# A change to a kernel

A Trainium2 kernel in raw Bass. Each change is traced through the code before it is run; then its result is given, and at the end why.

## The inputs

From the reference program:

~~~python
kernel_name = 'mk_prb_d2_jaxref_r8_d0c187'
~~~

The reference program's inputs, by name, type and shape:

~~~text
L0_attn_x: float32 [2, 1024, 128]
L0_attn_Wq: float32 [128, 128]
L0_attn_Wk: float32 [128, 128]
L0_attn_Wv: float32 [128, 128]
L0_attn_gate_W: float32 [128, 128]
L0_attn_gate_b: float32 [128]
L0_attn_p_W: float32 [128, 128]
L0_attn_p_b: float32 [128]
L0_attn_clock_W: float32 [128, 1]
L0_attn_clock_b: float32 [1]
L0_attn_out_W: float32 [128, 128]
L0_attn_out_b: float32 [128]
L0_attn_ln1_g: float32 [128]
L0_attn_ln1_b: float32 [128]
L0_attn_ln2_g: float32 [128]
L0_attn_ln2_b: float32 [128]
L0_attn_mlp_W1: float32 [128, 512]
L0_attn_mlp_b1: float32 [512]
L0_attn_mlp_W2: float32 [512, 128]
L0_attn_mlp_b2: float32 [128]
L0_ffn_w1_w: float32 [512, 128]
L0_ffn_w1_s: float32 [512]
L0_ffn_w2_w: float32 [512, 128]
L0_ffn_w2_s: float32 [512]
L0_ffn_h1_w: float32 [512, 512]
L0_ffn_h1_s: float32 [512]
L0_ffn_h2_w: float32 [512, 512]
L0_ffn_h2_s: float32 [512]
L0_ffn_w3_w: float32 [128, 512]
L0_ffn_w3_s: float32 [128]
L1_attn_conv_w: float32 [128, 1, 3, 3]
L1_attn_pe_w: float32 [128, 128]
L1_attn_qkv_w: float32 [384, 128]
L1_attn_out_w: float32 [128, 128]
L1_ffn_Wq: float32 [128, 128]
L1_ffn_Wk: float32 [128, 128]
L1_ffn_Wv: float32 [128, 128]
L1_ffn_Wo: float32 [128, 128]
L1_ffn_bo: float32 [128]
L1_ffn_Wr: float32 [128, 8]
L1_ffn_We1: float32 [8, 128, 512]
L1_ffn_be1: float32 [8, 512]
L1_ffn_We2: float32 [8, 512, 128]
L1_ffn_be2: float32 [8, 128]
L1_ffn_ln1_g: float32 [128]
L1_ffn_ln1_b: float32 [128]
L1_ffn_ln2_g: float32 [128]
L1_ffn_ln2_b: float32 [128]
~~~

## The kernel

This version passes the check below. Parts that the changes do not touch are left out, as marked.

~~~python
from contextlib import ExitStack
import math
import numpy as np
import concourse.bass as bass
from concourse import mybir
ALU = mybir.AluOpType
ACT = mybir.ActivationFunctionType
AX = mybir.AxisListType
F32 = mybir.dt.float32
BF16 = mybir.dt.bfloat16
P = 128
D = 128
BATCH, SEQ = 2, 1024
# ... lines 14 to 23 left out
KT = SEQ // P
# ... lines 25 to 30 left out
EARLY_PAIRS = ((0, 2), (6,))
# ... lines 32 to 100 left out
def build(nc, t, out):
    ctx = ExitStack()
    with ctx:
# ... lines 104 to 107 left out
        ps = ctx.enter_context(nc.psum_tensor("ps", [P, 8, 512], F32))
# ... lines 109 to 175 left out
        S = {n: sem(n) for n in (
# ... lines 177 to 182 left out
            "l_var l_sd l_n l_t_psum l_t_kept lq_ready hi_kept parts_kept lv_ready lv_kept conv_done pe_ready "
# ... lines 184 to 186 left out
        att = [{n: sem(f"{n}{a}") for n in (
            "peak_scores_ready peak_bank_free scores_ready probs_done av_steps out_kept m_split_ready "
            "va_ready rows_zeroed slots_ready out_back early_scores_ready early_bank_free").split()} for a in range(2)]
        for a in range(2):
            att[a]["out_stored"] = [sem(f"out_stored{a}_{n}") for n in range(2)]
            att[a]["qk_loaded"] = [sem(f"qk_loaded{a}_{n}") for n in range(SLOTS)]
            att[a]["m_loaded"] = [sem(f"m_loaded{a}_{n}") for n in range(SLOTS)]
# ... lines 194 to 199 left out
        for A in att:
# ... lines 201 to 228 left out
        def _(dve):
# ... lines 230 to 419 left out
            def convolution(i):
# ... lines 421 to 426 left out
                v.scalar_tensor_tensor(out=y3(0, SEQ - 1), in0=x3(1, SEQ), scalar=col("conv", 2),
                                       in1=y3(0, SEQ - 1), op0=ALU.mult, op1=ALU.add).then_inc(S["conv_done"], 1)
# ... lines 429 to 438 left out
            def split_maxima(a, neg, rest, part):
# ... lines 440 to 443 left out
                v.tensor_copy(part(2), rest).then_inc(att[a]["m_split_ready"], 1)
            def early_maxima(a, i, s, k):
                A, b = att[a], EARLY_PAIRS[a][k % len(EARLY_PAIRS[a])]
# ... lines 447 to 449 left out
                v.tensor_reduce(maxima[:, bass.ds(i * 16 + s * KT + k, 1)], pair, AX.X, ALU.max,
                                negate=True).then_inc(A["early_bank_free"], 1)
                if s and k == KT - 1:
                    dve.wait_ge(A["early_bank_free"], len(EARLY_PAIRS[a]) + 17 * i + 16)
# ... lines 454 to 457 left out
                    v.tensor_copy(m_t[:, :, :].rearrange("p c q -> p (c q)")[:, bass.ds(i * P, P)],
                                  ps[0:PARTS * 16, EARLY_PAIRS[a][0], 0:P // 2].bitcast(BF16)).then_inc(
                        A["early_bank_free"], 1)
            def heads_out(a, b):
                dve.wait_ge(att[a]["out_back"], 64 * (b + 1))
# ... lines 463 to 473 left out
            def attention(a):
                A = att[a]
# ... lines 476 to 508 left out
            with dve.Fori(0, BATCH) as i:
                link.enter(i, 4)
                for s in range(2):
                    n, at = 2 * i + s, blk(i, s)
                    dve.wait_ge(S["pe_ready"], n + 1)
                    dve.wait_ge(S["conv_done"], BATCH)
# ... lines 515 to 616 left out
        def _(pe):
# ... lines 618 to 735 left out
                    groups = MLP_GROUPS[qt]
                    if groups:
                        mlp_group(*groups[0])
                    pe.wait_ge(S["p_ready"], KT * i + qt + 1)
                    pe.wait_ge(S["p_t_kept"], FREE + KT * i + qt)
                    if qt == 0:
                        pe.wait_ge(S["x2_kept"], FREE + 2 * i)
                    for kt in range(qt + 1):
                        ins = nc.tensor.transpose(ps[:, 2 + kt // 4, (kt % 4) * P:(kt % 4 + 1) * P],
                                                  probs[:, qt % 2, kt * P:(kt + 1) * P], ident)
                    ins.then_inc(S["p_t_psum"], 1)
                    if groups:
                        mlp_group(*groups[1])
                    pe.wait_ge(S["p_t_kept"], FREE + KT * i + qt + 1)
                    if qt >= 2:
                        pe.wait_ge(S["av_kept"], FREE + KT * i + qt - 1)
                    for kt in range(qt + 1):
                        ins = mm(ps[:, (4, 7)[qt % 2], 0:P], v_s[:, kt * P:(kt + 1) * P],
                                 probs_t[:, kt * P:(kt + 1) * P], start=kt == 0, stop=kt == qt)
                    ins.then_inc(S["av_ready"], 1)
                pe.wait_ge(S["av_kept"], FREE + KT * i + KT)
                for s in range(2):
                    for j in range(BT):
                        t0 = (s * BT + j) * P
                        ins = mm(ps[:, 2 + s, j * P:(j + 1) * P], ao_t[:, t0:t0 + P], w0[:, W0["out"]:W0["out"] + D],
                                 start=True, stop=True)
                    ins.then_inc(S["x2_ready"], 1)
            pe.wait_ge(S["y_done"], FREE + BLOCKS)
            pe.wait_ge(S["exp_done"], FREE + KT * BATCH)
            pe.wait_ge(S["p_t_kept"], FREE + KT * BATCH)
            def turn_4(i):
                for s, bank in enumerate((0, 7)):
                    pe.wait_ge(S["m_n"], 2 * i + s + 1)
                    pe.wait_ge(S["m_t_kept"], FREE + 2 * i)
                    turn(bank, lambda j: stage[:, s, j * P:(j + 1) * P]).then_inc(S["m_t_psum"], 1)
            def first_4(i):
                for s in range(2):
                    pe.wait_ge(S["m_t_kept"], FREE + 2 * i + s + 1)
                    for fc in range(FC):
                        if i or s:
                            pe.wait_ge(S["m1_done"], FREE + 8 * i + 4 * s - 4 + fc + 1)
                        at = W0["m1"] + fc * P
                        mm(ps[:, 1 + fc, :], w0[:, at:at + P], stage_t[:, s, :], start=True, stop=True).then_inc(
                            S["m1_ready"], 1)
            def second_4(i):
                for s in range(2):
                    pe.wait_ge(S["m1_done"], FREE + 8 * i + 4 * s + 4)
                    pe.wait_ge(S["m2_kept"], FREE + 2 * i)
                    for j in range(BT):
                        for fc in range(FC):
                            at = W0["m2"] + fc * D
                            ins = mm(ps[:, 5 + s, j * P:(j + 1) * P],
                                     (h0, h1)[s][:, fc * BLK + j * P:fc * BLK + (j + 1) * P],
                                     w0[:, at:at + D], start=fc == 0, stop=fc == FC - 1)
                    ins.then_inc(S["m2_ready"], 1)
            turn_4(0)
            first_4(0)
            turn_4(1)
            second_4(0)
            first_4(1)
            second_4(1)
            pe.wait_ge(landed["w1"], 16 * NDMA["w1"])
            pe.wait_ge(S["m_t_kept"], FREE + BLOCKS)
            pe.wait_ge(S["m1_done"], FREE + FC * BLOCKS)
            wcol = lambda name, n=P: w1[:, W1[name]:W1[name] + n]
            for i in range(BATCH):
                for s, bank in enumerate((0, 7)):
                    pe.wait_ge(S["l_n"], 2 * i + s + 1)
                    pe.wait_ge(S["l_t_kept"], FREE + 2 * i)
                    turn(bank, lambda j: stage[:, s, j * P:(j + 1) * P]).then_inc(S["l_t_psum"], 1)
                for s in range(2):
                    n = 2 * i + s
                    pe.wait_ge(S["l_t_kept"], FREE + n + 1)
                    pe.wait_ge(S["parts_kept"], FREE + 4 * i)
                    for m, w in enumerate(("q", "k")):
                        mm(ps[:, 1 + 2 * s + m, :], wcol(w), stage_t[:, s, :], start=True, stop=True).then_inc(
                            S["lq_ready"], 1)
                    pe.wait_ge(S["lv_kept"], FREE + 2 * i)
                    pe.wait_ge(S["m2_kept"], FREE + BLOCKS)
                    for j in range(BT):
# ... lines 816 to 828 stand in the diff
                ins.then_inc(att[a]["early_scores_ready"], 1)
                if s and k == KT - 1:
                    wait_apart(pe, att[a]["m_split_ready"], i + 1)
                    wait_apart(pe, att[a]["early_bank_free"], 17 * i + 17)
                    nc.tensor.transpose(ps[0:PARTS * 16, EARLY_PAIRS[a][0], 0:P // 2].bitcast(BF16),
                                        m_split[:, 0].rearrange("p a k -> p (a k)"), ident_b[:, :]).then_inc(
                        att[a]["early_scores_ready"], 1)
# ... lines 836 to 849 stand in the diff
                        for h in range(4):
# ... lines 851 to 859 stand in the diff
                items = Count()
                def peaks(i, c, k):
                    sl = slot[c % SLOTS]
                    if k == 0:
                        use = i + c // SLOTS
                        pe.wait_ge(A["qk_loaded"][c % SLOTS], 64 * (use + 1))
                        pe.wait_ge(A["rows_zeroed"], SLOTS * i + c + 1)
                    b = 2 * (items.n % 2)
                    pe.wait_ge(A["peak_bank_free"], items.next())
                    h, qt = k // KT, k % KT
                    for f in range(2):
                        at = h * SEQ + f * 512
                        ins = mm(ps[:, b + f, :], sl[:, 0, h * SEQ + qt * P:h * SEQ + (qt + 1) * P],
                                 sl[:, 1, at:at + 512], start=True, stop=True)
                    ins.then_inc(A["peak_scores_ready"], 1)
                def turn_maxima(i, c):
                    b = 2 * (items.n % 2)
                    wait_apart(pe, A["m_split_ready"], SLOTS * i + c + 1)
                    wait_apart(pe, A["peak_bank_free"], items.next())
                    nc.tensor.transpose(ps[0:PARTS * 16, b, 0:P // 2].bitcast(BF16),
                                        m_split[:, c % 2].rearrange("p a k -> p (a k)"), ident_b[:, :]).then_inc(
                        A["peak_scores_ready"], 1)
                def scores(i, c, s, tiles):
                    sl = slot[c % SLOTS]
                    if s == 0 and 0 in tiles:
                        pe.wait_ge(A["m_loaded"][c % SLOTS], 16 * (i + c // SLOTS + 1))
                    for q in tiles:
                        tile = 32 * c + 4 * s + q
                        pe.wait_ge(A["probs_done"], 32 * SLOTS * i + tile + 1 - (2 if q % 2 else 4) + CREDIT)
                        h, half = q // 2, q % 2
                        mm(ps[:, SCORE_BANK[q], :], sl[:, 1, h * SEQ + s * P:h * SEQ + (s + 1) * P],
                           sl[:, 0, h * SEQ + half * 512:h * SEQ + (half + 1) * 512],
                           start=True, stop=True).then_inc(A["scores_ready"], 1)
                def sums(i, c, s):
                    if s == 0:
                        pe.wait_ge(A["va_ready"], SLOTS * i + c + 1)
                        pe.wait_ge(A["out_kept"], FREE + SLOTS * i + c)
                    pe.wait_ge(A["probs_done"], 32 * SLOTS * i + 32 * c + 4 * s + 4 + CREDIT)
                    vals = values(a, c)
                    for q in range(4):
                        h = q // 2
                        ins = mm(ps[32 * q:32 * q + 32, 7, :], vals[:, (h * KT + s) * 32:(h * KT + s + 1) * 32],
                                 probabilities(a, s)[:, q * 512:(q + 1) * 512], start=s == 0, stop=s == KT - 1)
                    ins.then_inc(A["av_steps"], 1)
                def unit(i, c, left, beside=None):
                    plan = peak_plan(left)
                    for s in range(1, KT + 1):
                        def step(tiles):
                            if s < KT:
                                scores(i, c, s, tiles)
                            elif left:
                                scores(i, c + 1, 0, tiles)
                        def for_maxima(items_):
                            for ahead, k in items_:
                                if k is None:
                                    turn_maxima(i, c + ahead)
                                else:
                                    peaks(i, c + ahead, k)
                        step((0, 1))
                        for_maxima(plan[s][:1])
                        step((2,))
                        if a == 0 and left >= 2:
                            for_maxima(plan[s][1:2])
                            step((3,))
                            sums(i, c, s - 1)
                            for_maxima(plan[s][2:])
                        else:
                            sums(i, c, s - 1)
                            step((3,))
                            for_maxima(plan[s][1:])
                        if beside:
                            beside(s)
                peaks(0, 2, 0)
                peaks(0, 2, 1)
                scores(0, 0, 0, range(4))
                with pe.Fori(0, UNITS // SLOTS - 1) as i:
                    items.enter(i, 17 * SLOTS)
                    for c in range(SLOTS):
                        unit(i, c, 3)
                    items.leave(UNITS // SLOTS - 1)
# ... lines 940 to 953 left out
            pe.wait_ge(att[0]["early_bank_free"], len(EARLY_PAIRS[0]) + 2 * 17)
# ... lines 955 to 966 left out
            def batch_0_of_first(c, s, last_peak):
                if (c, s) == (2, 4):
                    pe.wait_ge(att[0]["peak_bank_free"], last_peak)
# ... lines 970 to 972 left out
            def batch_0_of_second(c, s, last_peak):
                if (c, s) == (2, 6):
                    pe.wait_ge(att[1]["peak_bank_free"], last_peak)
# ... lines 976 to 983 left out
            pe.wait_ge(att[1]["rows_zeroed"], SLOTS)
            for n in range(2):
                pe.wait_ge(att[1]["qk_loaded"][n], 64)
# ... lines 987 to 989 left out
            with pe.Fori(0, BATCH) as i:
                for s in range(2):
# ... lines 992 to 1009 left out
                    for e in range(EXP):
                        if e + 1 < EXP:
                            up(e + 1)
                        if e == 0:
                            pe.wait_ge(S["gb_ready"], n + 1)
                            pe.wait_ge(att[1]["early_bank_free"], 17 * i + KT * s + 1)
# ... lines 1016 to 1019 left out
                        else:
                            if e == 1:
                                pe.wait_ge(S["gt_kept"], 2 * n + 2)
                            early_peaks(1, i, s, e - 1)
# ... lines 1024 to 1030 left out
                    early_peaks(1, i, s, EXP - 1)
            pe.wait_ge(S["up_done"], FREE + 4 * EXP * BLOCKS)
            pe.wait_ge(S["down_kept"], FREE + EXP * BLOCKS)
            pe.wait_ge(att[1]["early_bank_free"], len(EARLY_PAIRS[1]) + 2 * 17)
# ... lines 1035 to 1037 left out
        def _(act):
# ... lines 1039 to 1199 left out
            def attention(a):
                A = att[a]
# ... lines 1202 to 1260 left out
        def _(pool):
# ... lines 1262 to 1265 left out
            for a in range(2):
                pool.sem_inc(att[a]["early_bank_free"], len(EARLY_PAIRS[a]))
# ... lines 1268 to 1272 left out
            def attention(a):
                A = att[a]
# ... lines 1275 to 1313 left out
                if a == 0:
                    pool.wait_ge(S["conv_done"], BATCH)
# ... lines 1316 to 1329 left out
            pool.wait_ge(att[0]["av_steps"], KT * UNITS + PCREDIT)
            attention(1)
        @block.sync
        def _(sp):
# ... lines 1334 to 1351 left out
            with sp.Fori(0, BATCH) as i:
                for s in range(2):
                    for m, (dram, parts, runs) in enumerate(((qs_dram, q_parts, Q_RUNS), (ks_dram, k_parts, K_RUNS))):
                        sp.wait_ge(S["parts_kept"], FREE + 2 * (2 * i + s) + m + 1)
                        for first, count, part in runs:
                            dst = dram[first:first + count, bass.ds(i, 1), :, s * BLK:(s + 1) * BLK].rearrange(
# ... lines 1358 to 1363 left out
            def attention(a):
                A = att[a]
# ... lines 1366 to 1371 left out
                def fetch(i, c):
                    for m in range(2):
                        for h in range(2):
                            sp.dma_start(slot[c % SLOTS][0:n_rows, m, h * SEQ:(h + 1) * SEQ],
                                         one_of(heads[m], i * SLOTS + c)[h]).then_inc(A["qk_loaded"][c % SLOTS], 16)
# ... lines 1377 to 1383 left out
                def maxima(c, early=False):
                    if early:
                        sp.wait_ge(A["early_bank_free"], len(EARLY_PAIRS[a]) + 17)
# ... lines 1387 to 1477 left out
~~~

## The check

Each version is built for the chip and then run in the instruction-level simulator with its race detector on. The run must end, and the outputs must be finite and agree with the reference within bounds. A version can fail by a data race, a semaphore race, a deadlock, NaN or inf, wrong values, a read of memory that it has not written, or a refusal by the build. The simulator fills memory that was never written with NaN and refuses most reads of bytes that still belong to an earlier tile.

## Change 1, to the kernel above

~~~diff
--- before.py
+++ after.py
@@ -816,13 +816,13 @@
                         ins = mm(ps[:, 5 + s, j * P:(j + 1) * P], stage_t[:, s, j * P:(j + 1) * P], wcol("v"),
                                  start=True, stop=True)
                     ins.then_inc(S["lv_ready"], 1)
-            pe.wait_ge(S["conv_done"], BATCH)
             pe.wait_ge(S["l_t_kept"], FREE + BLOCKS)
             pe.wait_ge(S["parts_kept"], FREE + 2 * BLOCKS)
             pe.wait_ge(S["lv_kept"], FREE + BLOCKS)
             def early_peaks(a, i, s, k):
                 b = EARLY_PAIRS[a][k % len(EARLY_PAIRS[a])]
-                pe.wait_ge(att[a]["early_bank_free"], 17 * i + KT * s + k + 1)
+                first = len(EARLY_PAIRS[a]) if s == k == 0 else 1
+                pe.wait_ge(att[a]["early_bank_free"], 17 * i + KT * s + k + first)
                 for f in range(2):
                     ins = mm(ps[:, b + f, :], slots[:, bass.ds(i * (4 * SEQ) + s * SEQ + k * P, P)],
                              slots[:, bass.ds(i * (4 * SEQ) + (2 + s) * SEQ + f * 512, 512)], start=True, stop=True)
@@ -836,14 +836,19 @@
             with pe.Fori(0, BATCH) as i:
                 for s in range(2):
                     n = 2 * i + s
+                    pe.wait_ge(S["conv_done"], i + 1)
                     pe.wait_ge(S["bv_kept"], FREE + 2 * n)
                     mm(ps[:, 4, :], wcol("pe"), y_t[:, blk(i, s)], start=True, stop=True).then_inc(S["pe_ready"], 1)
+                    for m in range(2):
+                        pe.wait_ge(att[0]["qk_loaded"][m], 64)
+                        early_peaks(0, i, s, m)
                     pe.wait_ge(S["xs_kept"], FREE + n + 1)
                     for m in range(2):
                         pe.wait_ge(S["bq_kept"], FREE + 2 * n)
                         at = W1["qkv"] + m * P
                         mm(ps[:, 5 + m, :].rearrange("p (h t) -> p h t", h=8), w1[:, at:at + P], xs[:, :, 0, :],
                            start=True, stop=True).then_inc(S["bq_ready"], 1)
+                        early_peaks(0, i, s, 2 + m)
                     for g in range(2):
                         pe.wait_ge(S["bv_kept"], FREE + 2 * n)
                         at = W1["qkv"] + 2 * P
@@ -851,9 +856,8 @@
                             ins = mm(ps[:, (7, 4)[g], h * D:(h + 1) * D], xs[:, 4 * g + h, :, :].rearrange(
                                 "p c t -> p (c t)"), w1[:, at:at + P], start=True, stop=True)
                         ins.then_inc(S["bv_ready"], 1)
-                    for m in range(2):
-                        pe.wait_ge(att[0]["qk_loaded"][m], 64)
-                    for k in range(KT):
+                        early_peaks(0, i, s, 4 + g)
+                    for k in range(6, KT):
                         early_peaks(0, i, s, k)
             def attention(a):
                 A = att[a]
~~~

### Trace

1. Hunks in order.
   - PE loses `pe.wait_ge(S["conv_done"], BATCH)` ahead of its loop.
   - `early_peaks` gains `first`, which raises the `early_bank_free` threshold only at s == k == 0.
   - Inside the loop, `pe.wait_ge(S["conv_done"], i + 1)` appears before the matmul on `y_t`.
   - Of the sixteen `early_peaks(0, …)` calls of a batch, twelve move. k = 0, 1 come before `xs_kept`, k = 2, 3 each after one of the two bq matmuls, k = 4, 5 each after one of the bv groups, and k = 6, 7 stay at the end. The `qk_loaded` waits move with k = 0, 1.
   - Places touched: banks 0–3 (pairs 0 and 2), `slots`, and neighbouring banks 4–7.

2. Is y_t ready under the weaker wait? The only printed increment is one per `convolution(i)`, on its last instruction, and the full count is BATCH = 2. Value 1 therefore means the first convolution has finished and 2 means both. The moving operand is `y_t[:, blk(i, s)]`, which belongs to batch i, and `convolution(i)` writes along that batch's SEQ. One engine makes both increments. The call order is left out; taken in index order, the threshold covers the read.

3. Can an early peak hit a bank still holding earlier results? The stage before used bank 0 (`turn`), banks 1–4 (`1 + 2 * s + m`), 5–6 (lv) and 7. The waits `l_t_kept >= FREE + BLOCKS`, `parts_kept >= FREE + 2 * BLOCKS` and `lv_kept >= FREE + BLOCKS` all remain before the loop. Banks 0–3 are free at i = 0.

4. Counts of `early_bank_free` for a = 0, after Pool's initial 2:
   - i = 0: k = 0 needs 2, k = 1 needs 2, and k = 2 needs 3, meaning maximum 0 has read pair 0. At s = 1, k = 0 the threshold is 9, so seven maxima (k = 0..6) are done; pair 0 was last used by k = 6.
   - k = 7 at s = 1 needs 16, so fourteen maxima are done and its pair 2 was last read by the fourteenth. The transpose into bank 0 waits for 17, the fifteenth maximum, which read pair 0.
   - i = 1: k = 0 needs 17 + 2 = 19, which is 2 + 16 maxima + the copy of the transposed maxima.

5. Is the raise needed? With the old threshold, 18 would be reached after sixteen maxima, before the copy out of bank 0. Formerly the `xs_kept` wait stood ahead of that write, and now it does not. The new `first` = 2 puts the copy before the write. For a = 1 the length is 1, so nothing changes there.

6. Are the slots loaded? At m = 0, i = 0 the columns are 0..127 and 2·SEQ.. within the first 4·SEQ, which is slot 0; `qk_loaded[0] >= 64` precedes them, matching four DMAs of 16. For i = 1 the columns begin at 4·SEQ, slot 1, whose semaphore was already waited at i = 0, m = 1. The rows beyond `n_rows` are zeroed by code left out. Pool waits for `conv_done` BATCH in its own stream, so it did not lean on PE's removed wait. Whether the load chain needs `xs` or bq from this loop is not printed.

7. Neighbouring banks: pe writes 4, bq 5 and 6, bv 7 and 4. None meets 0–3, so DVE reading a pair while PE fills another bank satisfies the bank-by-quadrant collision rule of the Trainium skill's PSUM page. The bq and bv waits are unchanged.

8. Can the new order deadlock? PE formerly issued bq0, bq1, bv0, bv1 before any peak. Now peak 2, after bq0, needs maximum 0, so bq1 waits for DVE; peaks 3 to 5 similarly hold bv0 and bv1 behind maxima 1 to 3. If DVE called `early_maxima(0, …, 0)` only after waiting on `bq_ready` = 2 or on bv, a cycle would close. Lines 515–616, holding those calls, are left out and the diff does not alter them. The printed lines show no such cycle: `early_maxima` needs only its own scores, which PE issues for k = 0, 1 right after `pe_ready`. This stays unproved.

9. Does the removed BATCH wait order anything else? DVE has its own `conv_done` BATCH wait in the loop and Pool has another. PE's second batch waits for 2. Transpose placement and `m_split_ready` are unchanged at k = 7.

10. Weighing: no printed line yields a race or wrong operand. The riskiest new access is the i = 1 write to bank 0, closed by threshold 19. The remaining danger is a hang if the unseen DVE order does not match. The forecast is that the version passes.

Verdict before the run: it passes the check (chance of passing: 66 in 100).

### Result

The version passed the check.

## Why change 1 passed

A near version failed with a data race:

~~~text
PsumBankConflict: PSUM bank conflict (core 0): PE WRITE(ps) and the earlier DVE READ(ps) both use PSUM bank 0, partitions 0-31, and nothing orders them: the earlier instruction is DVE instruction #510 and engine PE is only synchronized with DVE instructions through #509.
Prior Instruction I-1171 : DVE TensorCopy out=[dt.bfloat16@m_t_set:R[DVE_tmp_1176][[256, 48], [1, 128]]] in=[dt.bfloat16@ps_set:[[8192, 48], [1, 128]]]  update:S[early_bank_free0]++1
[cut]
~~~

From that version to this one:

~~~diff
--- before.py
+++ after.py
@@ -822,5 +822,6 @@
             def early_peaks(a, i, s, k):
                 b = EARLY_PAIRS[a][k % len(EARLY_PAIRS[a])]
-                pe.wait_ge(att[a]["early_bank_free"], 17 * i + KT * s + k + 1)
+                first = len(EARLY_PAIRS[a]) if s == k == 0 else 1
+                pe.wait_ge(att[a]["early_bank_free"], 17 * i + KT * s + k + first)
                 for f in range(2):
                     ins = mm(ps[:, b + f, :], slots[:, bass.ds(i * (4 * SEQ) + s * SEQ + k * P, P)],
~~~

The code's credit count decides this. For `a = 0`, Pool starts `early_bank_free` at `len(EARLY_PAIRS[0])` = 2. Each batch then adds 17: sixteen from `tensor_reduce`, and a last one from the `tensor_copy` that reads the transposed maxima out of bank 0. The most fragile place is the first early peak of batch 1, which writes pair 0, banks 0 and 1.

With `+ 1` it waits for 17 + 0 + 0 + 1 = 18, which is 2 + 16. All the maxima are done, but the copy need not be. With `first = len(EARLY_PAIRS[a])` it waits for 19, and the copy makes the nineteenth increment.

The near version's message shows exactly this gap. DVE `TensorCopy` #510, with `update:S[early_bank_free0]++1`, reads bank 0 while PE is only synchronized through #509. The lines that differ are the threshold alone.

Before the change, `early_peaks(0, …)` stood behind the `xs_kept`, `bq_kept` and `bv_kept` waits of that batch. One of these likely ordered the copy, but the lines that increment them are left out. Elsewhere one credit suffices: k = 1 of batch 1 already waits for 19, and k = 2 for 20. The PSUM page makes the conflict one of bank and quadrant.

On a chip. No chip run of this version is shown, and a pass in the simulator leaves that open.

The trace in hindsight. The forecast was right. Steps 4 and 5 decided it: the old value 18 admits PE after sixteen maxima, and 19 includes the copy. These counts hold, and the near version's message confirms them.

Step 8 has a false part: "peaks 3 to 5 similarly hold bv0 and bv1 behind maxima 1 to 3". Only peaks 3 and 4, needing maxima 1 and 2, stand before bv0 and bv1; peak 5 follows bv1.

The run ended, so step 8's doubt about a hang is settled in the simulator, as are step 2's call order and step 6's load chain. Step 6's zeroed rows and slot layout, and step 8's claim that `early_maxima` needs only its own scores, rested on left-out lines.

To carry over. When writes to a credited bank move ahead of other waits, recount the credit at each loop re-entry and check that its threshold includes the last reader of that bank, here the extra copy after the maxima.
